# Attention, gated feed-forward with half the activations dropped, routed low-rank experts

A Trainium2 kernel in Tile, and a series of changes to it. Each change is traced through the code, then its result is given.

The kernel runs attention in a Python loop over head groups, and meanwhile the Pool queue loads weight blocks, forms their Winograd sums and stores them in the DRAM tiles `ts`. The feed-forward part then treats token tiles in four pairs: `gate` and the up projection (both through `widen`), a bitwise threshold search in `drop_small`, the transposes in `turned`, `down`, and `experts`. Its work is described as tasks of a `Plan`, which orders them by dependency, rank, modelled cost and counted buffers. Each of `pe`, `dve`, `act` and `pool` keeps its instructions in that program order, and Tile adds the waits for data and for slots. The pools `ring`, `hS`, `s0`, `s1`, `sel`, `xd`, `ps_g` and `ps_x` hold weights, factors, activations, masks and PSUM results in few slots.

## The inputs

The reference program's inputs, by name, type and shape:

~~~text
x: float32 [16, 64, 1024]
ctx_1024: float32 [16, 1601, 256]
mask_SxS2_ff0: float32 [64, 1601]
L0_attn_w_gate: float32 [2752, 1024]
L0_attn_w_up: float32 [2752, 1024]
L0_attn_w_down: float32 [1024, 2752]
L0_ffn_router_w: float32 [8, 1024]
L0_ffn_router_b: float32 [8]
L0_ffn_A: float32 [8, 16, 1024]
L0_ffn_Bm: float32 [8, 1024, 16]
~~~

## The kernel

This version passes the check below. Parts that the changes do not touch are left out, as marked.

~~~python
import math
from contextlib import ExitStack
import concourse.bass as bass
import concourse.tile as tile
from concourse import mybir
from concourse.masks import make_identity
from concourse._compat import with_exitstack
F32 = mybir.dt.float32
I32 = mybir.dt.int32
BF16 = mybir.dt.bfloat16
I16 = mybir.dt.int16
U8 = mybir.dt.uint8
AF = mybir.ActivationFunctionType
ALU = mybir.AluOpType
AX = mybir.AxisListType
PSUM = bass.MemoryType.PSUM
P = 128
B, S, D = 16, 64, 1024
T, C = 1601, 256
HD = 32
NT = B * S // P
NTC = (T + P - 1) // P
TL = T - (NTC - 1) * P
PARTS = [(0, 289), (289, 801), (801, 1089), (1089, T)]
NCH = len(PARTS)
I = 2752
IC = 344
NIC = I // IC
NH = D // P
NIB = (I + P - 1) // P
NCC = NIC // 2
NB = NIB // 2
PARTS_D = [(0, 3), (3, 6), (6, 9), (9, NB)]
HC = D // 2
WC = 3 * HC
GW, DW = NCC * (NH // 2) * IC, NB * HC
NU = 16
assert I % 2 == 0
K_ZERO = I // 2
E, R = 8, 16
SCALING = 8.0 / R
EPS = 1e-5
LOWEST = -3.0e38
# ... lines 44 to 58 left out
):
    nc = tc.nc
    const = ctx.enter_context(tc.tile_pool(name="const", bufs=1))
    dram = ctx.enter_context(
        tc.tile_pool(name="dram", bufs=1, space=bass.MemoryType.DRAM)
    )
    small = ctx.enter_context(tc.tile_pool(name="small", bufs=4))
    ident = const.tile([P, P], F32, name="ident")
    make_identity(nc, ident)
    neg_half = const.tile([P, 1], F32, name="neg_half")
# ... lines 69 to 71 left out
        def __init__(self, engine):
            self.engine = engine
        def __getattr__(self, op):
            def emit(*args, **kwargs):
                return tc.keep_in_program_order(getattr(self.engine, op)(*args, **kwargs))
            return emit
    pe, dve, act = InOrder(nc.tensor), InOrder(nc.vector), InOrder(nc.scalar)
    pool, sp_queue = InOrder(nc.gpsimd), InOrder(nc.sync)
    class Norm:
        def __init__(self, xt, name):
            self.xt, self.name = xt, name
            self.st = small.tile([P, 2, 6], F32, tag="st", name=f"st_{name}")
        def half(self, j):
            dve.bn_stats(self.st[:, j, :], self.xt[:, j * 512 : (j + 1) * 512])
        def end(self):
            name = self.name
            mv = small.tile([P, 2], F32, tag="mv", name=f"mv_{name}")
            dve.bn_aggr(mv, self.st)
            ve = small.tile([P, 1], F32, tag="ve", name=f"ve_{name}")
            dve.tensor_scalar(ve, mv[:, 1:2], EPS, None, ALU.add)
            rstd = small.tile([P, 1], F32, tag="rstd", name=f"rstd_{name}")
            pool.tensor_tensor(rstd, ve, neg_half, ALU.pow)
            self.mean, self.rstd = mv[:, 0:1], rstd
    early, late = ExitStack(), ExitStack()
    def new_pool(stack, name, bufs, side="left", space=bass.MemoryType.SB):
        return stack.enter_context(
            tc.tile_pool(name=name, bufs=bufs, side=side, space=space, reuse_waits="tile")
        )
# ... lines 100 to 113 left out
    xs = [dram.tile([P, D], F32, tag=f"xs{i}", name=f"xs{i}") for i in range(NT)]
    ts = [
        dram.tile([4, P, w.shape[2]], F32, tag=f"ts{k}", name=f"ts{k}")
# ... lines 117 to 119 left out
    def sum_columns(u):
        w, t = (wg, wu, wd)[u // NU], ts[u // NU]
        n = w.shape[2] // NU
        cols = slice(u % NU * n, (u % NU + 1) * n)
        return [q.rearrange("j p f -> p j f")[:, :, cols] for q in (w, t)], n
    def sums_in(u):
        (w, _), n = sum_columns(u)
        sums[u] = twp.tile([P, 4, DW // NU], F32, tag="tw", name=f"tw{u}")[:, :, :n]
        pool.dma_start(sums[u], w)
    def sums_made(u):
        b11, b12, b21, b22 = (sums[u][:, j, :] for j in range(4))
        pool.tensor_tensor(b12, b12, b11, ALU.subtract)
        pool.tensor_tensor(b22, b22, b12, ALU.subtract)
        pool.tensor_tensor(b11, b22, b11, ALU.subtract)
        pool.tensor_tensor(b21, b21, b22, ALU.subtract)
    def sums_out(u):
        (_, t), _ = sum_columns(u)
        pool.dma_start(t, sums[u])
    def load_x(i, parts=1):
        x[i] = xp.tile([P, D], F32, tag="x", name=f"x{i}")
        for j in range(parts):
            cols = slice(j * D // parts, (j + 1) * D // parts)
            sp_queue.dma_start(x[i][:, cols], x_in[i * P : (i + 1) * P, cols])
    mask2 = a1.tile([P, T], F32, name="mask2")
    qT, kv, oT, rs_tok = {}, {}, {}, {}
    def load_kv(b):
        kT = [ktp.tile([P, T], F32, tag="kT", name=f"kT{b}_{h}") for h in range(2)]
        v = [vp.tile([P, NTC, P], F32, tag="v", name=f"v{b}_{h}") for h in range(2)]
# ... lines 148 to 167 left out
    def scaled_rows(i, norm, engine):
        xn = xnp.tile([P, 2, 4, 4, HD], F32, tag="xn", name=f"xn{i}")
        xv = x[i].rearrange("p (h g r d) -> p h r g d", h=2, g=4, r=4)
        for h in range(2):
            engine.tensor_scalar(
                xn[:, h], xv[:, h], norm.mean, norm.rstd, ALU.subtract, ALU.mult
            )
        return xn
    def turn_queries(i, xn, h):
        if h == 0:
            qT[i] = qtp.tile([P, 2, 2, 4, S], F32, tag="qt", name=f"qt{i}")
        pt = ps_t.tile([P, 4, P], F32, tag="pt", name=f"ptq{i}_{h}")
        for r in range(4):
            pe.transpose(pt[:, r, :], xn[:, h, r].rearrange("p g d -> p (g d)"), ident)
        act.activation(
            qT[i][:, h].rearrange("p b r s -> p r b s"),
            pt.rearrange("p r (b s) -> p r b s", b=2),
            AF.Copy, scale=1.0 / math.sqrt(HD),
        )
    class Group:
        def __init__(self, b, h, rh):
            self.b, self.h, self.rh = b, h, rh
            self.name = f"{b}_{h}_{rh}"
            self.sc, self.pT = {}, {}
        def scores(self, c, spare=False):
            b, h, rh = self.b, self.h, self.rh
            if c == 0:
                self.sc = [
                    scp.tile([P, T], F32, tag=f"sc{g}", name=f"sc{g}_{self.name}")
                    for g in range(4)
                ]
                self.mx = small.tile([P, 4, NCH], F32, tag="mx", name=f"mx_{self.name}")
                self.sums = small.tile([P, 4], F32, tag="sums", name=f"sums_{self.name}")
# ... lines 201 to 206 left out
            for g in range(4):
                home, tag = homes[g][spare]
                ps = home.tile([P, 512], F32, tag=tag, name=f"ps{g}_{self.name}_{c}")
# ... lines 210 to 220 left out
        def masked(self, c, heads=range(4)):
# ... lines 222 to 233 left out
            if c == NCH - 1 and 2 in heads:
                self.nm = small.tile([P, 4], F32, tag="nm", name=f"nm_{self.name}")
                dve.tensor_reduce(self.nm, self.mx, AX.X, ALU.max, negate=True)
        def softmax(self, g):
            act.activation(
                self.sc[g], self.sc[g], AF.Exp, bias=self.nm[:, g : g + 1], scale=1.0,
                accum_out=self.sums[:, g : g + 1],
            )
        def turn(self, heads):
            copies, rest = [], None
            for g in heads:
                self.pT[g] = ptp.tile([P, NTC, P], F32, tag="pT", name=f"pT{g}_{self.name}")
            parts = [(g, q, q + 4) for g in heads for q in range(0, NTC - 1, 4)]
            for g, c0, c1 in parts + [(g, NTC - 1, NTC) for g in heads]:
                w = min(P, T - c0 * P)
                if w < P and rest:
                    pt = rest
                else:
                    pt = ps_t.tile([P, 4, P], F32, tag="pt", name=f"pt{g}_{self.name}_{c0}")
                k = 0
                if w < P:
                    k, rest = heads.index(g), pt
                for c in range(c0, c1):
                    pe.transpose(
                        pt[:w, k + c - c0, :], self.sc[g][:, c * P : c * P + w], ident
                    )
                copies.append(
                    (self.pT[g][:w, c0:c1, :], pt[:w, k : k + c1 - c0, :])
                )
            return copies
        def values(self, c0, c1):
            if c0 == 0:
                self.po = ps_o.tile([P, 512], F32, tag="po", name=f"po_{self.name}")
                self.po = self.po[:, :P]
            po, v = self.po, kv[self.b][1][self.h]
            for c in range(c0, c1):
                w = min(P, T - c * P)
                for g in range(4):
                    pe.matmul(
                        po[g * HD : (g + 1) * HD, :],
                        v[:w, c, g * HD : (g + 1) * HD],
                        self.pT[g][:w, c, :],
                        start=(c == 0),
                        stop=(c == NTC - 1),
                    )
        def keep(self):
            i, bb = self.b // 2, self.b % 2
            if bb == 0 and self.h == 0 and self.rh == 0:
                oT[i] = otp.tile([P, 2, 4, 2, S], F32, tag="oT", name=f"oT{i}")
                rs_tok[i] = small.tile([P, 2, 4, 4], F32, tag="rs", name=f"rs{i}")
            act.copy(
                oT[i][:, self.h, 2 * self.rh : 2 * self.rh + 2, bb, :],
                self.po.rearrange("p (r s) -> p r s", r=2),
            )
            for rl in range(2):
                dve.reciprocal(
                    rs_tok[i][bb * S : (bb + 1) * S, self.h, 2 * self.rh + rl, :],
                    self.sums[rl * S : (rl + 1) * S, :],
                )
    att = {}
    def finish_tile(i, h, home=ps_t, tag="pt"):
        if h == 0:
            att[i] = xnp.tile([P, 2, 4, 4, HD], F32, tag="xn", name=f"att{i}")
        rows = att[i][:, h]
        pt = home.tile([P, 4, P], F32, tag=tag, name=f"pto{i}_{h}")
# ... lines 299 to 302 left out
        def add():
            pool.tensor_tensor(
                rows, rows, rs_tok[i][:, h].unsqueeze(3).to_broadcast([P, 4, 4, HD]),
                ALU.mult,
            )
            xv = x[i].rearrange("p (h g r d) -> p h r g d", h=2, g=4, r=4)
            pool.tensor_tensor(xv[:, h], xv[:, h], rows, ALU.add)
# ... lines 310 to 319 left out
    warm = ps_t.tile([P, 4, P], F32, tag="pt", name="warm")
# ... lines 321 to 333 left out
    for n in range(ng):
# ... lines 335 to 341 left out
        if n == ng - 3:
            for j in range(2):
                x[j] = xp.tile([P, D], F32, tag="x", name=f"x{j}_f")
                sp_queue.dma_start(x[j], xs[j])
        for d in range(2):
# ... lines 347 to 351 left out
            if i < NT and d == 1 and m >= 6:
                turn_queries(i, xn, m - 6)
            if n > 8 and 3 <= 2 * m + d <= 4:
                copy, add = finish_tile(i - 2, 1 - d)
                act.copy(*copy)
            copies = group.turn((2 * d, 2 * d + 1))
            on_act = 3 if last else 5
            for copy in copies[:on_act]:
                act.copy(*copy)
            if long:
                long[0].masked(long[1], (3, 0, 1, 2))
# ... lines 363 to 376 left out
                groups[n - 1].values(*((0, NTC // 2), (NTC // 2, NTC))[d])
                if d == 1:
                    groups[n - 1].keep()
            if d == 1 and 0 <= n - 3 < 3 * NU:
                sums_made(n - 3)
                sums_out(n - 3)
            if d == 1 and 0 <= n - 2 < 3 * NU:
                sums_in(n - 2)
            if i < NT:
                if (m, d) == (4, 0):
                    norm = Norm(x[i], f"q{i}")
                if (m, d) in ((4, 0), (5, 0)):
                    norm.half(m - 4)
                if (m, d) == (5, 1):
                    norm.end()
                    xn = scaled_rows(i, norm, pool)
            if last:
                xn = first[d].tile([P, D], F32, tag=("xn", "oT")[d], name=f"xn_f{d}")
                norm = Norm(x[d], f"f{d}")
                norm.half(0)
                norm.half(1)
                norm.end()
                dve.tensor_scalar(xn, x[d], norm.mean, norm.rstd, ALU.subtract, ALU.mult)
                first_xn[d] = xn
    early.close()
    ring = new_pool(ffn, "ring", 6)
    hsp = new_pool(ffn, "hS", 2)
    sp = {0: new_pool(ffn, "s0", 2)}
    ps_g = new_pool(ffn, "ps_g", 5, "left", PSUM)
    ps_x = new_pool(ffn, "ps_x", 2, "right", PSUM)
    tmu, tmv = new_pool(ffn, "tmu", 2), new_pool(ffn, "tmv", 3)
    selp = mp = rp = sump = xdp = ra_sb = bm_sb = rb_sb = marks = None
    def attention_over():
        nonlocal selp, mp, rp, sump, xdp, ra_sb, bm_sb, rb_sb, marks
        late.close()
        sp[1] = new_pool(ffn, "s1", 4)
        sump = new_pool(ffn, "S1", 1)
        xdp = new_pool(ffn, "xd", 1)
        selp = new_pool(ffn, "sel", 1)
        mw = new_pool(ffn, "moe_w", 1)
        mp = new_pool(ffn, "moe", 1)
        rp = new_pool(ffn, "route", 2)
        marks = ps_o.tile([P, 512], F32, tag="po", name="marks").bitcast(I32)
        ra_sb = mw.tile([P, NH, E + E * R], F32, name="ra_sb")
        nc.scalar.dma_start(ra_sb, ra)
        bm_sb = mw.tile([E * R, D], F32, name="bm_sb")
        nc.scalar.dma_start(bm_sb, bm)
        rb_sb = mw.tile([P, E], F32, name="rb_sb")
        nc.scalar.dma_start(rb_sb, router_b.to_broadcast([P, E]))
    def px_tile(shape, name):
        return ps_x.tile(shape, F32, tag="px", name=name)
    plan = Plan({"pg": 5, "px": 2, "u": 2, "v": 3, "hS": 2, "opening": 1})
    add = plan.add
    s, hS, held_h, hs, a, marked = {}, {}, {}, {}, {}, {0: [], 1: []}
    A11, A12, A22, S1, S2, S3, S4 = range(7)
    A21 = S3
    PRODUCTS = {
        1: (A11, (0, 0)), 2: (A12, (0, 2)), 3: (S4, (0, 3)), 4: (A22, (1, 2)),
        5: (S1, (1, 1)), 6: (S2, (1, 3)), 7: (S3, (1, 0)),
    }
    ORDER = [6, 1, 2, 5, 7, 3, 4]
    def weight_part(k, quarter, c0, c1, name):
        w = ring.tile([P, WC], F32, tag="w", name=name)[:, : c1 - c0]
        summed, q = quarter
        home = ts[k] if summed else (wg, wu, wd)[k]
        nc.sync.dma_start(w, home[q, :, c0:c1])
        return w
    def quad_turned(src, dst, rank, name, after):
        box, px = {}, plan.hold("px")
        def turn():
            pt = px_tile([P, 4, P], f"pt_{name}")
            for j in range(4):
                pe.transpose(pt[:, j, :], src()[:, j * P : (j + 1) * P], ident)
            box["pt"] = pt
        def copy():
            act.copy(dst(), box["pt"])
        t = add("PE", 0.55, turn, after, rank, takes=px)
        return add("ACT", 0.55, copy, [t], 0, frees=px)
    def normed(rows, xn, rank, name, after, margin=0.0):
        box = {}
        def stats():
            st = small.tile([P, 2, 6], F32, tag="st", name=f"st_{name}")
            for j in range(2):
                dve.bn_stats(st[:, j, :], rows()[:, j * 512 : (j + 1) * 512])
            mv = small.tile([P, 2], F32, tag="mv", name=f"mv_{name}")
            dve.bn_aggr(mv, st)
            ve = small.tile([P, 1], F32, tag="ve", name=f"ve_{name}")
            dve.tensor_scalar(ve, mv[:, 1:2], EPS, None, ALU.add)
            box.update(mv=mv, ve=ve)
        def power():
            rstd = small.tile([P, 1], F32, tag="rstd", name=f"rstd_{name}")
            pool.tensor_tensor(rstd, box["ve"], neg_half, ALU.pow)
            box["rstd"] = rstd
        def scale():
            dve.tensor_scalar(
                xn(), rows(), box["mv"][:, 0:1], box["rstd"], ALU.subtract, ALU.mult
            )
        t = add("DVE", 1.75, stats, after, rank, margin=margin)
        t = add("POOL", 0.6, power, [t], rank)
        return add("DVE", 0.85, scale, [t], rank)
    def widen(k, n, pair, rank, name, first, gated):
        i1, i2 = pair
        done = {i: [None] * NIC for i in pair}
        for c in range(NCC):
            box = {}
            banks = {p: plan.hold("pg") for p in ORDER}
            held_u, opening = plan.hold("u"), plan.hold("opening")
            def unit(p, c=c, box=box):
                factor, quarter = PRODUCTS[p]
                w = weight_part(
                    k, quarter, c * 4 * IC, (c + 1) * 4 * IC, f"w_{name}_{c}_{p}"
                )
                pg = ps_g.tile([P, HC], F32, tag="pg", name=f"pg_{name}_{c}_{p}")
                box[p] = pg[:, :IC]
                for j in range(NH // 2):
                    pe.matmul(
                        box[p], hS[n][:, factor, j, :], w[:, j * IC : (j + 1) * IC],
                        start=(j == 0), stop=(j == NH // 2 - 1),
                    )
            def home(i, half, c=c):
                return s[i][:, (half * NCC + c) * IC : (half * NCC + c + 1) * IC]
            def summed(dst, q0, q1, box=box, c=c, home=home):
                if dst == "u":
                    box[dst] = tmu.tile([P, HC], F32, tag="u", name=f"u_{name}_{c}")[:, :IC]
                elif dst not in box and not gated:
                    box[dst] = home(*dst)
                elif dst not in box:
                    box[dst] = tmv.tile([P, IC], F32, tag="v", name=f"v_{name}_{c}_{dst}")
                if q1:
                    dve.tensor_tensor(box[dst], box[q0], box[q1], ALU.add)
                else:
                    act.copy(box[dst], box[q0])
            def end(dst, box=box, home=home):
                rows = home(*dst)
                if gated:
                    pool.tensor_tensor(rows, rows, box[dst], ALU.mult)
                else:
                    act.activation(rows, rows, AF.Silu)
            def sum_task(args, deps, frees=(), takes=None, engine="DVE", f=summed):
                return add(
                    engine, 0.44, lambda: f(*args), deps, 0, takes=takes, frees=frees
                )
            def ended(dst, dep, frees=None, c=c, f=end):
                i, half = dst
                done[i][half * NCC + c] = add(
                    "POOL" if gated else "ACT", 0.9 if gated else 0.44, lambda: f(dst),
                    [dep] + (gated or []), 0, frees=frees,
                )
            t = {}
            for j, p in enumerate(ORDER):
                t[p] = add(
                    "PE", 2.32, lambda p=p, f=unit: f(p),
                    first(p) + ([t[ORDER[j - 1]]] if j else []), rank,
                    takes=(banks[p], None if j else opening),
                    frees=(
                        opening if p == 7 else None,
                        held_h[n] if (k, c, p) == (1, NCC - 1, 4) else None,
                    ),
                )
            c11, c12, c21, c22 = (i1, 0), (i1, 1), (i2, 0), (i2, 1)
            held = {q: plan.hold("v") if gated else None for q in (c11, c12, c21, c22)}
            t["p1"] = sum_task((c11, 1, None), [t[1]], banks[1], held[c11], "ACT")
            t["u"] = sum_task(("u", 6, c11), [t["p1"], t[6]], banks[6], held_u)
            t["11"] = sum_task((c11, 2, c11), [t["u"], t[2]], banks[2])
# ... lines 541 to 552 left out
    def gate(pair, n, rank, after):
        i1, i2 = pair
        engine, name, cost = (dve, "DVE", 0.62) if n == 0 else (pool, "POOL", 1.25)
        turned = []
        for i in pair:
            def start(i=i):
                s[i] = sp[i % 6 > 1].tile([P, NIB * P], F32, tag="s", name=f"s{i}")
                if i == i1:
                    hS[n] = hsp.tile([P, 7, NH // 2, P], F32, tag="hS", name=f"hS{n}")
                pool.memset(s[i][:, I:], 0.0)
                if i not in first_xn:
                    nc.sync.dma_start(s[i][:, D : 2 * D], xs[i])
            if i == i1:
                held_h[n] = plan.hold("hS")
            t = add(
                "POOL", 0.1, start, after(i), rank,
                takes=held_h[n] if i == i1 else None,
            )
            if i == i2:
                t.deps.append(began)
            began = t
            if i not in first_xn:
                t = normed(
                    lambda i=i: s[i][:, D : 2 * D], lambda i=i: s[i][:, :D], min(rank, 2),
                    f"f{i}", [t], 3.0,
                )
            for half, q in enumerate((A11, A12) if i == i1 else (A21, A22)):
                turned.append(
                    quad_turned(
                        lambda i=i, half=half: first_xn.get(i, s[i])[
                            :, half * HC : (half + 1) * HC
                        ],
                        lambda q=q: hS[n][:, q], rank, f"f{i}_{half}", [t],
                    )
                )
        def summed(dst, q0, q1, op):
            return lambda: engine.tensor_tensor(
                *(hS[n][:, q].rearrange("p k t -> p (k t)") for q in (dst, q0, q1)), op
            )
        hs[n] = turned
        t11, t12, t21, t22 = turned
        t1 = add(name, cost, summed(S1, A21, A22, ALU.add), [t21, t22], rank)
        t2 = add(name, cost, summed(S2, S1, A11, ALU.subtract), [t1, t11], rank)
        t3 = add(name, cost, summed(S3, A11, A21, ALU.subtract), [t1, t11], rank)
        t4 = add(name, cost, summed(S4, A12, S2, ALU.subtract), [t2, t12], rank)
        ready = {1: t11, 2: t12, 3: t4, 4: t22, 5: t1, 6: t2, 7: t3}
        return widen(0, n, pair, rank, f"g{n}", lambda p: [ready[p]] + (p == 6) * [t1, t3], None)
    def drop_small(pair, n, gated, after, up):
        box = {}
        def magnitudes():
            for j, i in enumerate(pair):
                a[j] = selp.tile([P, I], F32, tag=f"a{j}", name=f"a{i}")
                rank = selp.tile([P, I], I16, tag=f"rank{j}", name=f"rank{n}_{j}")
                box[f"rank{j}"], box[f"keep{j}"] = rank, rank.bitcast(BF16)
                dve.tensor_scalar(
                    a[j].bitcast(I32), s[i][:, :I].bitcast(I32), 0x7FFFFFFF, None,
                    ALU.bitwise_and,
                )
            box["junk0"] = selp.tile([P, I], U8, tag="junk0", name=f"junk{n}")
            box["junk1"] = selp.tile([P, I], U8, tag="junk1", name=f"junk1_{n}")
            cand = small.tile([P, 2], I32, tag="cand", name=f"cand{n}")
            dve.memset(cand, 1 << 30)
            box["cand"] = cand
            box["over"] = small.tile([P, 2], F32, tag="over", name=f"over{n}")
        t = add("DVE", 3.4, magnitudes, gated[pair[0]] + gated[pair[1]] + after, 1)
        upped = up([t])
        for bit in range(30, -1, -1):
            def below():
                dve.tensor_scalar(
                    box["junk0"], a[0], box["cand"][:, 0:1].bitcast(F32),
                    float(-K_ZERO), ALU.is_lt, ALU.add,
                    accum_out=box["over"][:, 0:1],
                )
            def signs():
                act.activation(
                    box["junk1"], a[1], AF.Sign, bias=box["cand"][:, 1:2].bitcast(F32),
                    scale=-1.0, accum_out=box["over"][:, 1:2],
                )
            def settle(bit=bit):
                gone = marks[:, 2 * bit : 2 * bit + 2]
                dve.tensor_scalar(
                    gone, box["over"], 0.0, float(1 << bit), ALU.is_ge, ALU.mult
                )
                cand = small.tile([P, 2], I32, tag="cand", name=f"cand{n}_{bit}")
                dve.scalar_tensor_tensor(
                    cand, box["cand"], (1 << bit) >> 1, gone,
                    ALU.bitwise_or, ALU.bitwise_xor,
                )
                box["cand"] = cand
                box["over"] = small.tile([P, 2], F32, tag="over", name=f"over{n}_{bit}")
            t0 = add("DVE", 3.15, below, [t], 3)
            t1 = add("ACT", 2.8, signs, [t], 3)
            t = add("DVE", 0.35, settle, [t0, t1], 1)
        def one_short():
            short = small.tile([P, 1], F32, tag="short", name=f"short{n}")
            thr1 = box["cand"][:, 1:2]
            dve.tensor_scalar(
                box["junk1"], a[1], thr1.bitcast(F32), float(-K_ZERO), ALU.is_le,
                ALU.add, accum_out=short,
            )
            step = small.tile([P, 1], I32, tag="step", name=f"step{n}")
            dve.tensor_scalar(step, short, 0.0, None, ALU.is_lt)
            dve.tensor_tensor(thr1, thr1, step, ALU.add)
        t = add("DVE", 3.5, one_short, [t], 2)
        kept = {}
        for j, i in enumerate(pair):
            def balance(j=j):
                b = small.tile([P, 1], F32, tag="bal", name=f"bal{n}_{j}")
                act.activation(
                    box["junk1"], a[j], AF.Sign, bias=box["cand"][:, j : j + 1].bitcast(F32),
                    scale=-1.0, accum_out=b,
                )
                box[f"bal{j}"] = b
            def ranks(j=j):
                thr = box["cand"][:, j : j + 1].bitcast(F32)
                eq = box["junk0"]
                dve.tensor_scalar(eq, a[j], thr, None, ALU.is_equal)
                dve.tensor_tensor_scan(box[f"rank{j}"], eq, eq, 0.0, ALU.add, ALU.max)
            def keep(j=j):
                rank, eq = box[f"rank{j}"], box["junk0"]
                thr = box["cand"][:, j : j + 1].bitcast(F32)
                ties = small.tile([P, 1], F32, tag="ties", name=f"ties{n}_{j}")
                dve.tensor_scalar(
                    ties, rank[:, I - 1 : I], box[f"bal{j}"], 0.5, ALU.subtract, ALU.mult
                )
                dve.scalar_tensor_tensor(eq, rank, ties, eq, ALU.is_gt, ALU.mult)
                dve.scalar_tensor_tensor(
                    box[f"keep{j}"], a[j], thr, eq, ALU.is_gt, ALU.add
                )
            if j == 0:
                tb = [add("ACT", 2.8, lambda j=j, f=balance: f(j), [t], 2) for j in range(2)]
            t = add("DVE", 7.6, ranks, [t] + tb[j:] + marked[j], 2)
            t = add("DVE", 6.4, keep, [t, tb[j]], 2)
            kept[i] = []
            for c in range(NCC):
                def zero(c=c, i=i, j=j):
                    rows, keep = (
                        q[:, :I].rearrange("p (h c) -> p h c", h=2)[
                            :, :, c * IC : (c + 1) * IC
                        ]
                        for q in (s[i], box[f"keep{j}"])
                    )
                    pool.tensor_tensor(rows, rows, keep, ALU.mult)
                deps = [t, upped[i][c], upped[i][NCC + c]]
                kept[i].append(add("POOL", 1.8, zero, deps, 0))
            marked[j] = kept[i]
            kept[i] = kept[i] * 2
        return kept, t
    def turned(pair, rank, upped):
        done = {i: [] for i in pair}
        for q in range(0, NIB, 4):
            n = min(4, NIB - q)
            chunks = range(q * P // IC, min(NIC - 1, ((q + n) * P - 1) // IC) + 1)
            for i in pair:
                box, px = {}, plan.hold("px")
                def turn(q=q, n=n, i=i, box=box):
                    pt = px_tile([P, 4, P], f"ptd_{i}_{q}")
                    for c in range(q, q + n):
                        pe.transpose(
                            pt[:, c - q, :], s[i][:, c * P : (c + 1) * P], ident
                        )
                    box["pt"] = pt
                def copy(q=q, n=n, i=i, box=box):
                    act.copy(
                        s[i][:, q * P : (q + n) * P],
                        box["pt"][:, :n, :].rearrange("p c t -> p (c t)"),
                    )
                t = add(
                    "PE", 0.12 * n + 0.1, turn, [upped[i][c] for c in chunks], rank, takes=px
                )
                done[i] += [add("ACT", 0.52, copy, [t], 0, frees=px)] * n
        return done
    def down(pair, n, rank, turns):
# ... lines 726 to 728 left out
        held_u, opening = plan.hold("u"), plan.hold("opening")
        def rows(quarter, j):
            b0, b1 = PARTS_D[j]
            if quarter == S1:
                return box["S1"][:, b0 * P : b1 * P]
            i, half = {
                A11: (i1, 0), S2: (i1, 0), A12: (i1, 1), S4: (i1, 1), S3: (i2, 0),
                A22: (i2, 1),
            }[quarter]
            return s[i][:, (half * NB + b0) * P : (half * NB + b1) * P]
        def turned(i, half, j):
            b0, b1 = PARTS_D[j]
            return turns[i][half * NB + b0 : half * NB + b1]
        def summed(j, dst, q0, q1, op):
            if dst == S1 and "S1" not in box:
                box["S1"] = sump.tile([P, NB * P], F32, tag="S1", name=f"S1_{n}")
            pool.tensor_tensor(rows(dst, j), rows(q0, j), rows(q1, j), op)
        def unit(p, j):
            quarter, weight = PRODUCTS[p]
            b0, b1 = PARTS_D[j]
            if j == 0:
                box[p] = ps_g.tile([P, HC], F32, tag="pg", name=f"pd_{n}_{p}")
            if p == 1 and j == 0:
                for i in pair:
                    x[i] = xdp.tile([P, D], F32, tag=f"x{i % 2}", name=f"xd{i}")
                    nc.sync.dma_start(x[i], xs[i])
            w = weight_part(2, weight, b0 * HC, b1 * HC, f"w_d{n}_{p}_{j}")
            for b in range(b0, b1):
# ... lines 757 to 760 left out
                )
        def task(engine, cost, f, args, deps, rank=0, **kw):
            return add(engine, cost, lambda: f(*args), deps, rank, **kw)
        def sum_tasks(dst, q0, q1, op, deps):
            return [
                task("POOL", 1.0, summed, (j, dst, q0, q1, op), deps(j), rank)
                for j in range(len(PARTS_D))
            ]
        def start_u():
            box["u"] = tmu.tile([P, HC], F32, tag="u", name=f"u_d{n}")
            act.copy(box["u"], box[1])
        def end_u():
            dve.tensor_tensor(box["u"], box[6], box["u"], ALU.add)
        def to_x(i, half, what, engine):
            xo = x[i][:, half * HC : (half + 1) * HC]
            engine.tensor_tensor(xo, box[what], xo, ALU.add)
# ... lines 777 to 785 left out
        def product(p, ready):
            t[p] = []
            for j, (b0, b1) in enumerate(PARTS_D):
                deps = ready(j) + parts[-1:]
                t[p].append(
                    task(
                        "PE", 0.865 * (b1 - b0), unit, (p, j), deps, rank,
                        takes=() if j else (banks[p], opening if p == 1 else None),
                        frees=opening if (p, j) == (6, 0) else None,
                    )
                )
                parts.append(t[p][-1])
# ... lines 798 to 811 left out
        ends = {}
        def added(q, what, frees=(), engine="DVE"):
            deps = ([ends[q]] if q in ends else []) + t[what][-1:]
            ends[q] = task(
                engine, 0.6 if engine == "DVE" else 1.25, to_x,
                (*rows_of[q], what, dve if engine == "DVE" else pool), deps, frees=frees,
            )
# ... lines 819 to 831 left out
    def experts(i, after):
        box = {}
        def row(name, width=E):
            return rp.tile([P, width], F32, tag=name, name=f"{name}_{i}")
        def first_largest(v, nm, name):
            eq, n, one = row(f"eq{name}"), row(f"n{name}"), row(f"one{name}")
            dve.tensor_scalar(eq, v, nm, 0.0, ALU.add, ALU.is_equal)
            dve.tensor_tensor_scan(n, eq, eq, 0.0, ALU.add, ALU.max)
            dve.scalar_tensor_tensor(one, n, 1.0, eq, ALU.is_equal, ALU.mult)
            return one
        def h3T():
            return s[i][:, D : 2 * D].rearrange("p (c t) -> p c t", c=NH)
        def logits():
            pl = px_tile([P, E + E * R], f"pl{i}")
            for k in range(NH):
                pe.matmul(
                    pl, h3T()[:, k, :], ra_sb[:, k, :],
                    start=(k == 0), stop=(k == NH - 1),
                )
            box["pl"] = pl
        def biased():
            lg, nm = row("lg"), row("nm", 1)
            dve.tensor_tensor(lg, box["pl"][:, :E], rb_sb, ALU.add)
            dve.tensor_reduce(nm, lg, AX.X, ALU.max, negate=True)
            box.update(lg=lg, nm=nm)
        def exponentials():
            p = row("p")
            act.activation(p, box["lg"], AF.Exp, bias=box["nm"], scale=1.0)
            box["p"] = p
        def choose():
            lg, nm = box["lg"], box["nm"]
            one1 = first_largest(lg, nm, "1")
            rest, m2, sel = row("rest"), row("m2", 1), row("sel")
            dve.scalar_tensor_tensor(rest, one1, LOWEST, lg, ALU.mult, ALU.add)
            dve.tensor_reduce(m2, rest, AX.X, ALU.max, negate=True)
            one2 = first_largest(rest, m2, "2")
            dve.tensor_tensor(sel, one1, one2, ALU.add)
            box["sel"] = sel
        def weigh():
            wt = row("wt")
            dve.tensor_tensor(wt, box["p"], box["sel"], ALU.mult)
            hw = mp.tile([P, E, R], F32, tag="hw", name=f"hw{i}")
            dve.tensor_tensor(
                hw,
                box["pl"][:, E:].rearrange("p (e r) -> p e r", e=E),
                wt.unsqueeze(2).to_broadcast([P, E, R]),
                ALU.mult,
            )
            box.update(hw=hw, wt=wt)
        def normaliser():
            den, rden, norm = row("den", 1), row("rden", 1), row("norm", 1)
            dve.tensor_reduce(den, box["wt"], AX.X, ALU.add)
            dve.reciprocal(rden, den)
            dve.tensor_scalar(norm, rden, SCALING, None, ALU.mult)
            box["norm"] = norm
        def turn():
            ph = px_tile([P, P], f"ph{i}")
            pe.transpose(ph, box["hw"].rearrange("p e r -> p (e r)"), ident)
            box["ph"] = ph
        def copy():
            hwT = mp.tile([E * R, P], F32, tag="hwT", name=f"hwT{i}")
            act.copy(hwT, box["ph"])
            box["hwT"] = hwT
        t = normed(lambda: x[i], lambda: s[i][:, :D], 1, f"m{i}", after)
        copies, pl, ph = [], plan.hold("px"), plan.hold("px")
        for g in range(2):
# ... lines 898 to 902 left out
            )
        tl = add("PE", 2.1, logits, copies, 0, takes=pl)
        tb = add("DVE", 0.4, biased, [tl], 1)
        te = add("ACT", 0.6, exponentials, [tb], 0)
        t = add("DVE", 2.1, choose, [tb], 1)
        t = add("DVE", 0.5, weigh, [te, t], 1, frees=pl)
        add("DVE", 0.6, normaliser, [t], 1)
        t = add("PE", 0.2, turn, [t], 0, takes=ph)
        t = add("ACT", 0.3, copy, [t], 0, frees=ph)
        done = []
        for j in range(2):
            cols = slice(j * 512, (j + 1) * 512)
            py = plan.hold("px")
            def back(j=j, cols=cols):
                py = px_tile([P, 512], f"py{i}_{j}")
                pe.matmul(py, box["hwT"], bm_sb[:, cols], start=True, stop=True)
                box["py", j] = py
            def result(j=j, cols=cols):
                dve.scalar_tensor_tensor(
                    s[i][:, cols], box["py", j], box["norm"], x[i][:, cols],
                    ALU.mult, ALU.add,
                )
                nc.sync.dma_start(out[i * P : (i + 1) * P, cols], s[i][:, cols])
            tb = add("PE", 0.9, back, [t], 0, takes=py)
            done.append(add("DVE", 0.7, result, [tb], 0, frees=py))
        return done
    pairs = [(i, i + 1) for i in range(0, NT, 2)]
    order = ["g0", "u0", "g1", "d0", "u1", "g2", "g3", "d1", "u2", "d2", "u3", "d3"]
    rank = {name: 10 + 10 * j for j, name in enumerate(order)}
    gated = [gate(pairs[0], 0, rank["g0"], lambda i: [])]
    t = add("PE", 2.9, lambda: groups[-1].values(0, NTC), [], rank["g0"] - 5)
    t = add("ACT", 0.3, lambda: groups[-1].keep(), [t], 0)
    def end():
        for h in range(2):
            copy, add = finish_tile(NT - 1, h, ps_x, "px")
            act.copy(*copy)
            add()
        nc.sync.dma_start(xs[NT - 1], x[NT - 1])
        attention_over()
    over = add("PE", 1.1, end, [t] + hs[0], rank["g0"] - 5)
    gated += [gate(pairs[n], n, rank[f"g{n}"], lambda i: [over]) for n in (1, 2)]
    ends, chosen = {}, []
    for n, pair in enumerate(pairs):
        kept, t = drop_small(
            pair, n, gated[n], chosen,
            lambda t: widen(1, n, pair, rank[f"u{n}"], f"u{n}", lambda p: t, t),
        )
        chosen = [t]
        turns = turned(pair, rank[f"d{n}"] - 1, kept)
        downed = down(pair, n, rank[f"d{n}"], turns)
        for i in pair:
            ends[i] = experts(i, downed[i])
        if n == 0:
            gated.append(
                gate(pairs[3], 3, rank["g3"], lambda i: ends[i - 6])
            )
    plan.run()
class Plan:
    class Hold:
        def __init__(self, kind):
            self.kind, self.freed_by = kind, None
    class Task:
        def __init__(self, engine, cost, emit, deps, rank, takes, margin):
            self.engine, self.cost, self.emit = engine, cost, emit
            self.deps, self.rank, self.takes, self.margin = list(deps), rank, takes, margin
            self.end = None
    def __init__(self, buffers):
        self.buffers, self.tasks = buffers, []
        self.hold = self.Hold
    def add(self, engine, cost, emit, deps, rank, takes=None, frees=None, margin=0.0):
        holds, frees = (
            [hold for hold in (h if isinstance(h, tuple) else (h,)) if hold]
            for h in (takes, frees)
        )
        task = self.Task(engine, cost, emit, deps, rank, holds, margin)
        for hold in frees:
            hold.freed_by = task
        self.tasks.append(task)
        return task
    def run(self):
        hop = 0.1
        waiting = {e: [] for e in ("PE", "DVE", "ACT", "POOL")}
        for n, task in enumerate(self.tasks):
            task.key = (task.rank, n)
            waiting[task.engine].append(task)
        for tasks in waiting.values():
            tasks.sort(key=lambda task: task.key)
# ... lines 990 to 992 left out
        def done(task, engine):
            hops = hop * (task.engine != engine)
            return task.end is not None and task.end + hops <= now + 1e-9
        def free_of(hold):
            held, count = taken[hold.kind], self.buffers[hold.kind]
            return len(held) < count or done(held[-count].freed_by, "")
# ... lines 999 to 1032 left out
):
# ... lines 1034 to 1042 left out
    def wide(w):
        w = np.asarray(w).reshape(2, NCC, IC, 2, NH // 2, P)
        return w.transpose(3, 0, 5, 1, 4, 2).reshape(4, P, GW)
# ... lines 1046 to 1059 left out
    for name, a in laid_out.items():
# ... lines 1061 to 1063 left out
        args.append(nc.dram_tensor(f"in_{name}_dram", a.shape, dt, kind="ExternalInput").ap())
    args.append(nc.dram_tensor("out_0_dram", (B * S, D), F32, kind="ExternalOutput").ap())
# ... lines 1066 to 1070 left out
~~~

## The check

Each version is built for the chip and then run in the instruction-level simulator with its race detector on. The run must end, and the outputs must be finite and agree with the reference within bounds. A version can fail by a data race (a PSUM bank conflict among them), a semaphore race, a deadlock, NaN or inf, wrong values, a read of memory that it has not written, or a refusal by the build. The simulator fills memory that was never written with NaN and refuses most reads of bytes that still belong to an earlier tile. Tile gives a tile its slot at its first write; tiles of one tag take their slots in the order in which the code first writes them, while other ready work may be reordered; a deadlock over slots is found when the kernel is built.

## Change 1, to the kernel above

~~~diff
--- before.py
+++ after.py
@@ -609,7 +609,7 @@
                     ALU.bitwise_and,
                 )
             box["junk0"] = selp.tile([P, I], U8, tag="junk0", name=f"junk{n}")
-            box["junk1"] = selp.tile([P, I], U8, tag="junk1", name=f"junk1_{n}")
+            box["junk1"] = box["rank1"].bitcast(U8)[:, :I]
             cand = small.tile([P, 2], I32, tag="cand", name=f"cand{n}")
             dve.memset(cand, 1 << 30)
             box["cand"] = cand
@@ -681,7 +681,7 @@
                 )
             if j == 0:
                 tb = [add("ACT", 2.8, lambda j=j, f=balance: f(j), [t], 2) for j in range(2)]
-            t = add("DVE", 7.6, ranks, [t] + tb[j:] + marked[j], 2)
+            t = add("DVE", 7.6, ranks, [t] + tb[j:], 2)
             t = add("DVE", 6.4, keep, [t, tb[j]], 2)
             kept[i] = []
             for c in range(NCC):
@@ -695,7 +695,6 @@
                     pool.tensor_tensor(rows, rows, keep, ALU.mult)
                 deps = [t, upped[i][c], upped[i][NCC + c]]
                 kept[i].append(add("POOL", 1.8, zero, deps, 0))
-            marked[j] = kept[i]
             kept[i] = kept[i] * 2
         return kept, t
     def turned(pair, rank, upped):
~~~

The change makes `junk1` a U8 view of the `rank1` tile instead of a tile of its own, and removes the uses of `marked`, through which `ranks` waited for the previous pair's `zero` tasks. Two things are to be checked: whether a pair's `ranks` for `j` of 1 follows every use of `junk1`, and whether its first write to `rank1`'s slot can wait for the previous pair's `zero` reads without a deadlock.

`junk1` is written by `signs`, `one_short` and two `balance` tasks. `ranks` for `j` of 0 lists `[t] + tb[j:]`, that is `one_short` and both `balance` tasks, and `ranks` for `j` of 1 follows `keep` of `j` 0. Every use of `junk1` precedes the filling of `rank1`.

`selp` has one slot per tag, and a pair's first write to `rank1` is now `signs` of bit 30. The slot needs the previous pair's `zero` reads of `keep1`, which list `upped[i][c]`. `order` puts `g3` before `d1` and `u2`: planned PE costs 65 + 66.6 + 65 after `g2`. Pair 2's `drop_small` chain costs 3.4 + 31 × 3.5 + 3.5 + 5.6 + 28 = 149, so pair 3's `signs` enters `act` before the last chunk of `u2` is summed.

That chunk's `p1` copy stands behind `signs` on `act`, and its other sums stand behind `settle`, which waits for `signs`, on `dve`. No `pg` bank is freed; five banks cannot take seven products. `end`, pair 2's `zero` and the release of `rank1` never come.

Verdict: it deadlocks.

Result: the version deadlocked.

~~~text
DeadlockException: Deadlock detected!
Tile xd6_18394 (needed by I-18395, InstDMACopy from kernel.py::753) is waiting for a slot of tag 'x0' of pool 'xd' (bufs=1); all of that tag's slots are held by xd4_17679.
Tile rank3_1_17400 (needed by I-17422, InstActivation from kernel.py::76) is waiting for a slot of tag 'rank1' of pool 'sel' (bufs=1); all of that tag's slots are held by rank2_1_16428.
Tile pg_u2_3_7_17504 (needed by I-17505, InstMatmult from kernel.py::76) is waiting for a slot of tag 'pg' of pool 'ps_g' (bufs=5); all of that tag's slots are held by pg_u2_2_4_17438, pg_u2_3_1_17465, pg_u2_3_2_17480, pg_u2_3_5_17497, pg_u2_3_6_17456.
[cut]
~~~

## Change 2, to the kernel above

~~~diff
--- before.py
+++ after.py
@@ -609,7 +609,7 @@
                     ALU.bitwise_and,
                 )
             box["junk0"] = selp.tile([P, I], U8, tag="junk0", name=f"junk{n}")
-            box["junk1"] = selp.tile([P, I], U8, tag="junk1", name=f"junk1_{n}")
+            box["junk1"] = box["rank1"].bitcast(U8)[:, :I]
             cand = small.tile([P, 2], I32, tag="cand", name=f"cand{n}")
             dve.memset(cand, 1 << 30)
             box["cand"] = cand
~~~

The change makes `junk1` a U8 view of the first `I` bytes of each row of `rank1`, and leaves the `marked` dependencies of `ranks` as they were. Two things are to be checked: whether `signs` of one pair can write `junk1` without a circular wait on the previous pair's `zero` reads of `keep1`, and whether both `balance` tasks have finished with `junk1` before `ranks` fills `rank1`.

The tag `rank1` has one slot in `selp`, and Tile grants it at the first write. That write was in `ranks`; through the view it is `signs` of bit 30, which depends on `magnitudes` alone. `marked[j]` is listed only by `ranks`, 31 bits later, so it does not hold `signs` back. `magnitudes` of pair 3 needs `g3` and pair 2's last `keep`, not `u2`, and `order` has `g3` before `d1` and `u2`. After `g2` the PE still has about 197 of planned cost up to the end of `u2`, against 149 for pair 2's search, ranks and keeps.

So `signs` of pair 3 reaches the head of `act` and waits for pair 2's `zero` tasks. Those wait for `upped`, the last chunk of `u2`. Its `p1` copy is behind `signs` on `act`, its remaining sums are behind the waiting `settle` on `dve`, and the five `pg` banks stay full. The circle is closed.

Both `balance` tasks are in `tb`, and `ranks` for `j` of 0 lists `tb[0:]`, so the second place holds.

Verdict: it deadlocks.

Result: the version deadlocked.

~~~text
DeadlockException: Deadlock detected!
Tile xd6_18394 (needed by I-18395, InstDMACopy from kernel.py::754) is waiting for a slot of tag 'x0' of pool 'xd' (bufs=1); all of that tag's slots are held by xd4_17679.
Tile rank3_1_17400 (needed by I-17422, InstActivation from kernel.py::76) is waiting for a slot of tag 'rank1' of pool 'sel' (bufs=1); all of that tag's slots are held by rank2_1_16428.
Tile pg_u2_3_7_17504 (needed by I-17505, InstMatmult from kernel.py::76) is waiting for a slot of tag 'pg' of pool 'ps_g' (bufs=5); all of that tag's slots are held by pg_u2_2_4_17438, pg_u2_3_1_17465, pg_u2_3_2_17480, pg_u2_3_5_17497, pg_u2_3_6_17456.
[cut]
~~~

## Change 3, to the kernel above

~~~diff
--- before.py
+++ after.py
@@ -427,7 +427,7 @@
         return ps_x.tile(shape, F32, tag="px", name=name)
     plan = Plan({"pg": 5, "px": 2, "u": 2, "v": 3, "hS": 2, "opening": 1})
     add = plan.add
-    s, hS, held_h, hs, a, marked = {}, {}, {}, {}, {}, {0: [], 1: []}
+    s, hS, held_h, hs, a = {}, {}, {}, {}, {}
     A11, A12, A22, S1, S2, S3, S4 = range(7)
     A21 = S3
     PRODUCTS = {
@@ -609,7 +609,7 @@
                     ALU.bitwise_and,
                 )
             box["junk0"] = selp.tile([P, I], U8, tag="junk0", name=f"junk{n}")
-            box["junk1"] = selp.tile([P, I], U8, tag="junk1", name=f"junk1_{n}")
+            box["junk1"] = box["rank1"].bitcast(U8)[:, :I]
             cand = small.tile([P, 2], I32, tag="cand", name=f"cand{n}")
             dve.memset(cand, 1 << 30)
             box["cand"] = cand
@@ -681,7 +681,7 @@
                 )
             if j == 0:
                 tb = [add("ACT", 2.8, lambda j=j, f=balance: f(j), [t], 2) for j in range(2)]
-            t = add("DVE", 7.6, ranks, [t] + tb[j:] + marked[j], 2)
+            t = add("DVE", 7.6, ranks, [t] + tb[j:], 2)
             t = add("DVE", 6.4, keep, [t, tb[j]], 2)
             kept[i] = []
             for c in range(NCC):
@@ -695,7 +695,6 @@
                     pool.tensor_tensor(rows, rows, keep, ALU.mult)
                 deps = [t, upped[i][c], upped[i][NCC + c]]
                 kept[i].append(add("POOL", 1.8, zero, deps, 0))
-            marked[j] = kept[i]
             kept[i] = kept[i] * 2
         return kept, t
     def turned(pair, rank, upped):
@@ -927,7 +926,7 @@
             done.append(add("DVE", 0.7, result, [tb], 0, frees=py))
         return done
     pairs = [(i, i + 1) for i in range(0, NT, 2)]
-    order = ["g0", "u0", "g1", "d0", "u1", "g2", "g3", "d1", "u2", "d2", "u3", "d3"]
+    order = ["g0", "u0", "g1", "d0", "u1", "g2", "d1", "u2", "g3", "d2", "u3", "d3"]
     rank = {name: 10 + 10 * j for j, name in enumerate(order)}
     gated = [gate(pairs[0], 0, rank["g0"], lambda i: [])]
     t = add("PE", 2.9, lambda: groups[-1].values(0, NTC), [], rank["g0"] - 5)
~~~

The change lays `junk1` over the bytes of `rank1`, removes `marked` and its dependencies, and moves `g3` behind `d1` and `u2` in `order`. Two things are to be checked: whether the planned order lets each pair's first write through `junk1` follow the previous pair's `zero` reads of `keep1` without a deadlock, and whether `g3` in its new place still obtains its `hS` and `s` slots.

`rank1` has one slot, and pair n+1 first writes it in `signs`, after `magnitudes`. `magnitudes` lists both tiles' gate results and `chosen`, the last `keep` of pair n. In the new `order` each gate stands behind the previous up projection: `u0` 20 and `g1` 30, `u1` 50 and `g2` 60, `u2` 80 and `g3` 90. A gate's 28 products cost 65, so the rank 0 sums and `end` tasks of the previous `u` are queued long before `signs`. Everything that pair n's `zero` lists therefore stands ahead of `signs`, and `zero` itself runs on `pool`. The slot wait ends. Inside a pair, `ranks` for `j` of 0 lists both `balance` tasks, so `junk1` is finished with.

`start` of `g3` takes the fourth `hS` hold of two, so it waits for `held_h[1]`, freed by product 4 of the last chunk of `u1`, rank 50. Tiles 6 and 7 use `sp[0]`, whose two slots held tiles 0 and 1. Their `start` lists `ends[i - 6]`, the `result` tasks behind `d0`, rank 40. Neither wait rests on work queued after `g3`.

Verdict: it passes the check.

Result: the version passed the check.

## Change 4, on top of change 3

~~~diff
--- before.py
+++ after.py
@@ -399,15 +399,15 @@
                 dve.tensor_scalar(xn, x[d], norm.mean, norm.rstd, ALU.subtract, ALU.mult)
                 first_xn[d] = xn
     early.close()
-    ring = new_pool(ffn, "ring", 6)
-    hsp = new_pool(ffn, "hS", 2)
+    ring = new_pool(ffn, "ring", 5)
+    hsp = new_pool(ffn, "hS", 3)
     sp = {0: new_pool(ffn, "s0", 2)}
     ps_g = new_pool(ffn, "ps_g", 5, "left", PSUM)
     ps_x = new_pool(ffn, "ps_x", 2, "right", PSUM)
     tmu, tmv = new_pool(ffn, "tmu", 2), new_pool(ffn, "tmv", 3)
-    selp = mp = rp = sump = xdp = ra_sb = bm_sb = rb_sb = marks = None
+    selp = mp = rp = sump = xdp = ra_sb = bm_sb = rb_sb = None
     def attention_over():
-        nonlocal selp, mp, rp, sump, xdp, ra_sb, bm_sb, rb_sb, marks
+        nonlocal selp, mp, rp, sump, xdp, ra_sb, bm_sb, rb_sb
         late.close()
         sp[1] = new_pool(ffn, "s1", 4)
         sump = new_pool(ffn, "S1", 1)
@@ -416,7 +416,6 @@
         mw = new_pool(ffn, "moe_w", 1)
         mp = new_pool(ffn, "moe", 1)
         rp = new_pool(ffn, "route", 2)
-        marks = ps_o.tile([P, 512], F32, tag="po", name="marks").bitcast(I32)
         ra_sb = mw.tile([P, NH, E + E * R], F32, name="ra_sb")
         nc.scalar.dma_start(ra_sb, ra)
         bm_sb = mw.tile([E * R, D], F32, name="bm_sb")
@@ -425,9 +424,9 @@
         nc.scalar.dma_start(rb_sb, router_b.to_broadcast([P, E]))
     def px_tile(shape, name):
         return ps_x.tile(shape, F32, tag="px", name=name)
-    plan = Plan({"pg": 5, "px": 2, "u": 2, "v": 3, "hS": 2, "opening": 1})
+    plan = Plan({"pg": 5, "px": 2, "u": 2, "v": 3, "opening": 1})
     add = plan.add
-    s, hS, held_h, hs, a = {}, {}, {}, {}, {}
+    s, hS, hs, a = {}, {}, {}, {}
     A11, A12, A22, S1, S2, S3, S4 = range(7)
     A21 = S3
     PRODUCTS = {
@@ -520,7 +519,7 @@
                 i, half = dst
                 done[i][half * NCC + c] = add(
                     "POOL" if gated else "ACT", 0.9 if gated else 0.44, lambda: f(dst),
-                    [dep] + (gated or []), 0, frees=frees,
+                    [dep] + ([gated[i][c]] if gated else []), 0, frees=frees,
                 )
             t = {}
             for j, p in enumerate(ORDER):
@@ -528,10 +527,7 @@
                     "PE", 2.32, lambda p=p, f=unit: f(p),
                     first(p) + ([t[ORDER[j - 1]]] if j else []), rank,
                     takes=(banks[p], None if j else opening),
-                    frees=(
-                        opening if p == 7 else None,
-                        held_h[n] if (k, c, p) == (1, NCC - 1, 4) else None,
-                    ),
+                    frees=opening if p == 7 else None,
                 )
             c11, c12, c21, c22 = (i1, 0), (i1, 1), (i2, 0), (i2, 1)
             held = {q: plan.hold("v") if gated else None for q in (c11, c12, c21, c22)}
@@ -562,15 +558,7 @@
                 pool.memset(s[i][:, I:], 0.0)
                 if i not in first_xn:
                     nc.sync.dma_start(s[i][:, D : 2 * D], xs[i])
-            if i == i1:
-                held_h[n] = plan.hold("hS")
-            t = add(
-                "POOL", 0.1, start, after(i), rank,
-                takes=held_h[n] if i == i1 else None,
-            )
-            if i == i2:
-                t.deps.append(began)
-            began = t
+            t = add("POOL", 0.1, start, after(i), rank)
             if i not in first_xn:
                 t = normed(
                     lambda i=i: s[i][:, D : 2 * D], lambda i=i: s[i][:, :D], min(rank, 2),
@@ -597,7 +585,7 @@
         t4 = add(name, cost, summed(S4, A12, S2, ALU.subtract), [t2, t12], rank)
         ready = {1: t11, 2: t12, 3: t4, 4: t22, 5: t1, 6: t2, 7: t3}
         return widen(0, n, pair, rank, f"g{n}", lambda p: [ready[p]] + (p == 6) * [t1, t3], None)
-    def drop_small(pair, n, gated, after, up):
+    def drop_small(pair, n, gated, after):
         box = {}
         def magnitudes():
             for j, i in enumerate(pair):
@@ -615,7 +603,6 @@
             box["cand"] = cand
             box["over"] = small.tile([P, 2], F32, tag="over", name=f"over{n}")
         t = add("DVE", 3.4, magnitudes, gated[pair[0]] + gated[pair[1]] + after, 1)
-        upped = up([t])
         for bit in range(30, -1, -1):
             def below():
                 dve.tensor_scalar(
@@ -629,7 +616,7 @@
                     scale=-1.0, accum_out=box["over"][:, 1:2],
                 )
             def settle(bit=bit):
-                gone = marks[:, 2 * bit : 2 * bit + 2]
+                gone = small.tile([P, 2], I32, tag="gone", name=f"gone{n}_{bit}")
                 dve.tensor_scalar(
                     gone, box["over"], 0.0, float(1 << bit), ALU.is_ge, ALU.mult
                 )
@@ -693,9 +680,7 @@
                         for q in (s[i], box[f"keep{j}"])
                     )
                     pool.tensor_tensor(rows, rows, keep, ALU.mult)
-                deps = [t, upped[i][c], upped[i][NCC + c]]
-                kept[i].append(add("POOL", 1.8, zero, deps, 0))
-            kept[i] = kept[i] * 2
+                kept[i].append(add("POOL", 1.8, zero, [t], 0))
         return kept, t
     def turned(pair, rank, upped):
         done = {i: [] for i in pair}
@@ -926,7 +911,7 @@
             done.append(add("DVE", 0.7, result, [tb], 0, frees=py))
         return done
     pairs = [(i, i + 1) for i in range(0, NT, 2)]
-    order = ["g0", "u0", "g1", "d0", "u1", "g2", "d1", "u2", "g3", "d2", "u3", "d3"]
+    order = ["g0", "g1", "g2", "u0", "d0", "u1", "g3", "d1", "u2", "d2", "u3", "d3"]
     rank = {name: 10 + 10 * j for j, name in enumerate(order)}
     gated = [gate(pairs[0], 0, rank["g0"], lambda i: [])]
     t = add("PE", 2.9, lambda: groups[-1].values(0, NTC), [], rank["g0"] - 5)
@@ -942,12 +927,13 @@
     gated += [gate(pairs[n], n, rank[f"g{n}"], lambda i: [over]) for n in (1, 2)]
     ends, chosen = {}, []
     for n, pair in enumerate(pairs):
-        kept, t = drop_small(
-            pair, n, gated[n], chosen,
-            lambda t: widen(1, n, pair, rank[f"u{n}"], f"u{n}", lambda p: t, t),
+        kept, t = drop_small(pair, n, gated[n], chosen)
+        chosen = [t]
+        upped = widen(
+            1, n, pair, rank[f"u{n}"], f"u{n}",
+            lambda p, kept=kept, i=pair[0]: kept[i][:1], kept,
         )
-        chosen = [t]
-        turns = turned(pair, rank[f"d{n}"] - 1, kept)
+        turns = turned(pair, rank[f"u{n}"] - 1, upped)
         downed = down(pair, n, rank[f"d{n}"], turns)
         for i in pair:
             ends[i] = experts(i, downed[i])
~~~

The change runs the up projection after `drop_small`, turns its result for `down`, keeps `gone` in `small`, gives `hS` three slots and `ring` five, and drops the `hS` holds. Two things are to be checked: whether the fourth `hS` tile's first write can wait for the first's readers without a deadlock, and whether `gated[i][c]` covers the columns of both halves that `end` multiplies.

`g0`, `g1` and `g2` fill the three `hS` slots, so no gate before `u0` waits for one. The fourth tile is written by the copies of `g3`, behind its `start`, which lists `ends[i - 6]`. Those are the `result` tasks of `experts` for tiles 0 and 1. They follow `downed`, whose products take the blocks that `turned` made from every chunk of `upped`, which is `u0`. The readers of the first tile are the factor sums on `dve` and the products of `g0` and `u0`, so they are queued before the copy is queued on `act`. The slot wait needs nothing behind that copy.

`zero(c)` views 2752 columns as two halves of 1376 and multiplies columns `c * IC` to `(c + 1) * IC` of each. `end` works on `home(i, half, c)`, which starts at (half × 4 + c) × 344, that is half × 1376 + c × 344. One `kept[i][c]` therefore covers exactly the two stretches that chunk c multiplies. `ended` lists `gated[i][c]` for either half, and the list has four entries for four values of c.

Verdict: it passes the check.

Result: the version passed the check.

## Change 5, to the kernel above

~~~diff
--- before.py
+++ after.py
@@ -441,7 +441,7 @@
         home = ts[k] if summed else (wg, wu, wd)[k]
         nc.sync.dma_start(w, home[q, :, c0:c1])
         return w
-    def quad_turned(src, dst, rank, name, after):
+    def quad_turned(src, dst, rank, name, after, takes=None):
         box, px = {}, plan.hold("px")
         def turn():
             pt = px_tile([P, 4, P], f"pt_{name}")
@@ -450,30 +450,51 @@
             box["pt"] = pt
         def copy():
             act.copy(dst(), box["pt"])
-        t = add("PE", 0.55, turn, after, rank, takes=px)
+        t = add("PE", 0.55, turn, after, rank, takes=(px, takes))
         return add("ACT", 0.55, copy, [t], 0, frees=px)
+    def measured(rows, junk, rank, name, after, margin=0.0, on_dve=False):
+        box = {}
+        def one(tag):
+            box[tag] = small.tile([P, 1], F32, tag=tag, name=f"{tag}_{name}")
+            return box[tag]
+        def stats(j):
+            if j == 0:
+                box["st"] = small.tile([P, 2, 6], F32, tag="st", name=f"st_{name}")
+            dve.bn_stats(box["st"][:, j, :], rows()[:, j * 512 : (j + 1) * 512])
+            if j == 1:
+                mv = small.tile([P, 2], F32, tag="mv", name=f"mv_{name}")
+                dve.bn_aggr(mv, box["st"])
+                dve.tensor_scalar(one("ve"), mv[:, 1:2], EPS, None, ALU.add)
+                dve.tensor_scalar(one("minus"), mv[:, 0:1], -1.0, None, ALU.mult)
+        def mean():
+            act.activation(
+                junk(), rows(), AF.Copy, scale=-1.0 / D, accum_out=one("minus")
+            )
+        def squares():
+            act.activation(
+                junk(), rows(), AF.Square, bias=box["minus"], scale=1.0,
+                accum_out=one("sq"),
+            )
+        def power():
+            if not on_dve:
+                pool.tensor_scalar(one("ve"), box["sq"], 1.0 / D, EPS, ALU.mult, ALU.add)
+            pool.tensor_tensor(one("rstd"), box["ve"], neg_half, ALU.pow)
+        if on_dve:
+            t = add("DVE", 0.7, lambda: stats(0), after[:1], rank, margin=margin)
+            t = add("DVE", 1.25, lambda: stats(1), after[1:] + [t], rank, margin=margin)
+            return box, add("POOL", 0.6, power, [t], rank)
+        t = add("ACT", 1.25, mean, after, rank, margin=margin)
+        t = add("ACT", 1.25, squares, [t], rank)
+        return box, add("POOL", 0.9, power, [t], rank)
     def normed(rows, xn, rank, name, after, margin=0.0):
-        box = {}
-        def stats():
-            st = small.tile([P, 2, 6], F32, tag="st", name=f"st_{name}")
-            for j in range(2):
-                dve.bn_stats(st[:, j, :], rows()[:, j * 512 : (j + 1) * 512])
-            mv = small.tile([P, 2], F32, tag="mv", name=f"mv_{name}")
-            dve.bn_aggr(mv, st)
-            ve = small.tile([P, 1], F32, tag="ve", name=f"ve_{name}")
-            dve.tensor_scalar(ve, mv[:, 1:2], EPS, None, ALU.add)
-            box.update(mv=mv, ve=ve)
-        def power():
-            rstd = small.tile([P, 1], F32, tag="rstd", name=f"rstd_{name}")
-            pool.tensor_tensor(rstd, box["ve"], neg_half, ALU.pow)
-            box["rstd"] = rstd
+        box, t = measured(rows, xn, rank, name, after, margin)
+        def shift():
+            box["shift"] = small.tile([P, 1], F32, tag="shift", name=f"shift_{name}")
+            pool.tensor_tensor(box["shift"], box["minus"], box["rstd"], ALU.mult)
         def scale():
-            dve.tensor_scalar(
-                xn(), rows(), box["mv"][:, 0:1], box["rstd"], ALU.subtract, ALU.mult
-            )
-        t = add("DVE", 1.75, stats, after, rank, margin=margin)
-        t = add("POOL", 0.6, power, [t], rank)
-        return add("DVE", 0.85, scale, [t], rank)
+            act.activation(xn(), rows(), AF.Identity, bias=box["shift"], scale=box["rstd"])
+        t = add("POOL", 0.3, shift, [t], rank)
+        return add("ACT", 1.1, scale, [t], rank)
     def widen(k, n, pair, rank, name, first, gated):
         i1, i2 = pair
         done = {i: [None] * NIC for i in pair}
@@ -553,7 +574,7 @@
     def gate(pair, n, rank, after):
         i1, i2 = pair
         engine, name, cost = (dve, "DVE", 0.62) if n == 0 else (pool, "POOL", 1.25)
-        turned = []
+        turned, ahead = [], 5 if n else rank
         for i in pair:
             def start(i=i):
                 s[i] = sp[i % 6 > 1].tile([P, NIB * P], F32, tag="s", name=f"s{i}")
~~~

The change replaces the `bn_stats` path of `normed` with `measured`, which sums on the scalar engine using `xn` as scratch, and applies the scaling there with a `shift` bias. Two things are to be checked: whether `minus`, `sq`, `rstd` and `shift` give the same normalised rows, and whether the earlier writes to `xn()` and the rotating `small` tiles harm no pending reader and cause no circular wait.

`mean` copies the row with scale -1/1024, and its accumulator sums the results, so `minus` is the negative mean. `squares` accumulates (x + minus)², and `power` forms sq/1024 + `EPS` to the power -0.5. `shift` is minus × rstd, and `scale` computes x × rstd + shift, which is (x - mean) × rstd. The Trainium skill's page "ScalarE: Activation LUTs" gives the same form, `func(scale * in + bias)`.

In `gate`, `xn()` is columns 0 to 1023 of a fresh `s` tile and the rows are columns 1024 to 2047; the first reader, `turn`, follows `scale`. In `experts`, `mean` lists `after`, so the products summed into `x[i]` have already been issued, and Tile makes the write wait for their reads.

`small` gives each tag four slots. Tiles 2 to 5 use four; 6 and 7 start behind `ends[0]` and `ends[1]`, and each `experts` pair adds two behind its `down`. The tile that takes a slot again is therefore behind a `down` or an `experts`, while `squares`, `power` and `shift` of the old tile have rank 1 or 2 and are queued soon after its `mean`. No circle forms.

Verdict: it passes the check.

Result: the version passed the check.

## Change 6, on top of change 4

~~~diff
--- before.py
+++ after.py
@@ -399,8 +399,8 @@
                 dve.tensor_scalar(xn, x[d], norm.mean, norm.rstd, ALU.subtract, ALU.mult)
                 first_xn[d] = xn
     early.close()
-    ring = new_pool(ffn, "ring", 5)
-    hsp = new_pool(ffn, "hS", 3)
+    ring = new_pool(ffn, "ring", 6)
+    hsp = new_pool(ffn, "hS", 2)
     sp = {0: new_pool(ffn, "s0", 2)}
     ps_g = new_pool(ffn, "ps_g", 5, "left", PSUM)
     ps_x = new_pool(ffn, "ps_x", 2, "right", PSUM)
~~~

The change returns `ring` to six buffers and `hsp` to two, while the plan keeps no `hS` holds and `order` keeps `g0`, `g1`, `g2` ahead of `u0`. Two things are to be checked: whether the pools opened in `ffn` still fit in SBUF, and whether the third gate's first write to `hS` can wait for the first pair's `u0` products without blocking work they need.

A `ring` slot is 1536 × 4 = 6144 bytes per partition, and an `hS` slot is 7 × 4 × 128 × 4 = 14336. Six and two slots take 36864 + 28672 = 65536 bytes. Five and three took 73728 in the version it starts from, so the pools need 8192 bytes less and fit.

`u0` reads `hS[0]`, and its products list `kept[i][:1]`, a `zero` task behind a search of 31 bits. The turns of pair 2 have rank 30 against 40 for `u0` and rest only on `over`, `start` and their `normed`. They are queued on `pe` and `act` ahead of `u0`, and no hold counts `hS`.

Both `hS` slots belong to pairs 0 and 1. The first copy of pair 2, `f4_0`, therefore waits on `act` for `u0` to finish with `hS[0]`. `f4_0` and `f4_1` keep both `px` slots. `f5_0` needs a third and stops `pe`, which keeps program order, in front of the products of `u0`. These would release `hS[0]`, so nothing moves.

Verdict: it deadlocks.

Result: the version deadlocked.

~~~text
DeadlockException: Deadlock detected!
Tile hS2_14096 (needed by I-14436, InstTensorCopy from kernel.py::76) is waiting for a slot of tag 'hS' of pool 'hS' (bufs=2); all of that tag's slots are held by hS0_14004, hS1_14088.
Tile pt_f5_0_14438 (needed by I-14439, InstMatmult from kernel.py::76) is waiting for a slot of tag 'px' of pool 'ps_x' (bufs=2); all of that tag's slots are held by pt_f4_0_14425, pt_f4_1_14430.
Tile w_g1_0_4_14538 (needed by I-14539, InstDMACopy from kernel.py::441) is waiting for a slot of tag 'w' of pool 'ring' (bufs=6); all of that tag's slots are held by w_g1_0_1_14470, w_g1_0_2_14486, w_g1_0_3_14520, w_g1_0_5_14494, w_g1_0_6_14453, w_g1_0_7_14512.
[cut]
~~~
